# A change to a kernel

A Trainium2 kernel in raw Bass. Each change is traced through the code before it is run; then its result is given, and at the end why.

## The kernel

This version passes the check below. Parts that the changes do not touch are left out, as marked.

~~~python
from contextlib import ExitStack
import concourse.bass as bass
from concourse import mybir
ALU = mybir.AluOpType
ACT = mybir.ActivationFunctionType
AX = mybir.AxisListType
F32 = mybir.dt.float32
F32R = mybir.dt.float32r
BF16 = mybir.dt.bfloat16
U32 = mybir.dt.uint32
P = 128
EPS = 1e-5
TAKEN = 1e30
TOP = 2
def at_least(eng, sem, n):
    if not isinstance(n, int) or n > 0:
        eng.wait_ge(sem, n)
def gated_block(nc, x, xT, ctxT, g2, wqT, wkT, bq, bk, sguT, sdT, wguT, wdT, out):
    NB, L, N = x.shape
    C = ctxT.shape[1]
    D = wqT.shape[1]
    E = wguT.shape[0]
    I = sdT.shape[0]
    LT, NT, CT = L // P, N // P, C // P
    KI = [P, P, I - 2 * P]
    IT = len(KI)
    TT = NB * LT
    TOK = TT * P
    ROW = N // 2 + 2
    DST, WT = N // 2, N // 2 + 1
    GU = 2 * I + E
    REG = P + TOK
    NE = (TOK * TOP + (P - 1) * E) // P
    SLOTS = 4
    ZS = 12
    QN = NE // SLOTS
    NQ = (NE + 2) // SLOTS + 1
    last_b = NB - 1
    ORDER = [IT - 1] + list(range(IT - 1))
    xg = nc.dram_tensor("xg", (E * REG + P, ROW), U32, kind="Internal").ap()
    z = nc.dram_tensor("z", (TOP * TOK + NE * P, N), BF16, kind="Internal").ap()
    with ExitStack() as ctx:
        def sb(name, shape, dt=F32):
            return ctx.enter_context(nc.sbuf_tensor(name, shape, dt))
        def sem(name):
            return ctx.enter_context(nc.semaphore(name))
        bank = [ctx.enter_context(nc.psum_tensor(f"bank{i}", [P, 512], F32)) for i in range(8)]
        bankXT = bank[4][:, :].bitcast(BF16)
        bankHT = bank[5][:, :].bitcast(BF16)
        bq_sb = sb("bq_sb", [P, 1])
        bk_sb = sb("bk_sb", [P, 1])
        g_sb = sb("g_sb", [P, 2])
        tg = sb("tg", [P, 3])
        less_mean = sb("less_mean", [P, 1])
        ones = sb("ones", [P, P])
        ident = sb("ident", [P, P])
        identb = sb("identb", [P, P], BF16)
        tri = sb("tri", [P, P])
        half = sb("half", [P, LT])
        down_idx = sb("down_idx", [P, LT, E])
        reset = sb("reset", [P, E, LT])
        region0 = sb("region0", [P, E])
        part = sb("part", [P, 1])
# ... lines 64 to 79 left out
        rexp_sb = sb("rexp_sb", [P, LT, E + 1])
        mask = [sb(f"mask{i}", [P, LT, E]) for i in range(TOP)]
        picked = sb("picked", [P, LT, E])
        rv = [sb(f"rv{i}", [P, LT]) for i in range(3)]
        rank_of = sb("rank_of", [P, TOP, LT])
        second = sb("second", [P, TOP, LT])
        token = sb("token", [P, TT])
        tot = sb("tot", [P, E, LT])
        upto = sb("upto", [P, E, LT])
        before = sb("before", [P, E, LT])
        filled = sb("filled", [P, E + 1])
        cwg = sb("cwg", [P, TOP, LT])
        slot = sb("slot", [P, TOP, LT], U32)
        carrier = sb("carrier", [P, LT])
        cnt = sb("cnt", [P, E])
# ... lines 95 to 99 left out
        powers = sb("powers", [P, 2 * SLOTS - 1])
        epack_i = sb("epack_i", [P, NQ], U32)
        erow = sb("erow", [P, NE], U32)
        padr = sb("padr", [P, ROW], U32)
        again = sb("again", [P, NE], U32)
        sent_i = sb("sent_i", [P, SLOTS], U32)
        dest = sb("dest", [P, NE], U32)
        wt = sb("wt", [P, NE], U32)
        desti = sb("desti", [P, SLOTS], U32)
        lnb = [sb(f"lnb{c}", [P, LT, ROW], U32) for c in range(TOP)]
        warm = sb("warm", [P, 1])
        acc = sb("acc", [P, TT, N])
        KP = NT // 2
        wgu_lo = sb("wgu_lo", [P, KP, E, 2 * I], BF16)
        top = -(-nc.sbuf_base // 32) * 32
        def place(items, start):
            made = []
            for name, shape, dt in items:
                start = -(-start // 32) * 32
                made.append(nc.alloc_sbuf_tensor_at(name, shape, dt, offset=start))
                n = 1
                for d in shape[1:]:
                    n *= d
                start += n * (2 if dt == BF16 else 4)
            assert start <= nc.sbuf_usable_end, (start, nc.sbuf_usable_end)
            return made, start
        (lnT_hi, lnT_lo), lnT_end = place((
            ("lnT_hi", [P, NT, L], F32R), ("lnT_lo", [P, NT, L], F32R)), top)
        (hT_hi, hT_lo), hT_end = place((
            ("hT_hi", [P, IT, L], F32R), ("hT_lo", [P, IT, L], F32R)), lnT_end)
        (sig,), sig_end = place((("sig", [P, 2, L], F32),), hT_end)
        (sgu_hi, sgu_lo, sd_hi, sd_lo), att = place((
            ("sgu_hi", [P, NT, GU], F32R), ("sgu_lo", [P, NT, GU], F32R),
            ("sd_hi", [P, IT, N], F32R), ("sd_lo", [P, IT, N], F32R)), sig_end)
        (xT_raw, cx, wq_sb, wk_sb, q_hi, q_lo, k_hi, k_lo, prob, xT_hi, xT_lo, probT_hi, probT_lo, lnr2), _end = place((
            ("xT_raw", [P, NT, L], F32), ("cx", [P, CT, L], F32), ("wq_sb", [P, CT, D], F32), ("wk_sb", [P, CT, D], F32),
            ("q_hi", [P, L], F32R), ("q_lo", [P, L], F32R), ("k_hi", [P, L], F32R), ("k_lo", [P, L], F32R),
            ("prob", [P, LT, L], F32), ("xT_hi", [P, NT, L], F32R), ("xT_lo", [P, NT, L], F32R),
            ("probT_hi", [P, NT, L], F32R), ("probT_lo", [P, NT, L], F32R), ("lnr2", [P, LT, N], F32)), att)
        (sgu_raw,), _ = place((("sgu_raw", [P, NT, GU], F32),), top)
        (sd_raw,), _ = place((("sd_raw", [P, IT, N], F32),), lnT_end)
        (xt, xTb, hrow, hTb, sigc, ysb), c_end = place((
            ("xt", [P, SLOTS, ROW], U32), ("xTb", [P, 2, NT, P], BF16), ("hrow", [P, 2, IT * P], BF16),
            ("hTb", [P, 2, IT, P], BF16), ("sigc", [P, 2, I], F32), ("ysb", [P, SLOTS, N], BF16)), top)
        assert c_end <= lnT_end
        (zb,), z_end = place((("zb", [P, ZS, N], BF16),), lnT_end)
        assert z_end <= hT_end
        (za,), za_end = place((("za", [P, TT, N], BF16),), sig_end)
        assert za_end <= att
        (wgu_hi, wd_sb), w_end = place((
            ("wgu_hi", [P, NT - KP, E, 2 * I], BF16), ("wd_sb", [P, IT, E, N], BF16)), att)
        (epack, slot_rows, slot_sum, tf, digits, big, big2, limit, over), big_end = place((
            ("epack", [P, NQ], F32), ("slot_rows", [P, SLOTS, NQ], F32), ("slot_sum", [P, SLOTS], F32),
            ("tf", [P, NE], F32),
            ("digits", [P, NQ, 2 * SLOTS - 1], F32),
            ("big", [P, max(NE, TT), E], F32), ("big2", [P, NE, E], F32), ("limit", [P, NE], F32), ("over", [P, NE], F32)), w_end)
        assert big_end <= _end
        xtb = xt[:].rearrange("p s r -> p (s r)").bitcast(BF16).rearrange("p (s r) -> p s r", s=SLOTS)
        lnb_rows = [v[:].rearrange("p j r -> p (j r)").bitcast(BF16).rearrange("p (j r) -> p j r", j=LT)[:, :, 0:N] for v in lnb]
        def wgu(k, e, lo, n):
            return wgu_lo[:, k, e, lo:lo + n] if k < KP else wgu_hi[:, k - KP, e, lo:lo + n]
        s = {n: sem(n) for n in (
            "ctx_in w_in small_in sgu_in sd_in wgu_in wgu2_in wd_in const gates split_hi split_lo "
            "stat1 var1 rstd1 stat2 var2 rstd2 coef ln2 proj qhi qlo t2 lnThi lnTlo xThi xTlo probT probTlo eng nmax expd rden prb tp "
            "xmm x1 base lgcopy lgT lgshift rexp pick order weight rank place placed scat rowsb rowsb2 sgate sup sigd hid hhi hlo dm shared "
            "sent packed xT_in padrows padout tabs cxt xev cgu csig ch ct cev cy yev dchain pchain didx za_in zsum comb outd").split()}
        s_xl = [sem(f"xt_in{i}") for i in range(SLOTS)]
        s_yd = [sem(f"y_out{i}") for i in range(SLOTS)]
        s_zl = [sem(f"z_in{i}") for i in range(ZS)]
        X_IN = [sem(f"x_in{b}") for b in range(NB)]
        QK_BANK = [2 if b == 1 else 0 for b in range(NB)]
        CONSTS = 18 + 2 * SLOTS - 1
        block = ctx.enter_context(nc.Block())
        @block.sync
        def _(sp):
            def load_x(b):
                sp.dma_start(acc[:, LT * b:LT * (b + 1), :], x[b].rearrange("(j p) n -> p j n", p=P)).then_inc(X_IN[b], 16)
            def load_ctx(b):
                sp.dma_start(cx[:], ctxT[b].rearrange("(k p) l -> p k l", p=P)).then_inc(s["ctx_in"], 16)
            def load_xT(b):
                sp.dma_start(xT_raw[:], xT[b].rearrange("(k p) l -> p k l", p=P)).then_inc(s["xT_in"], 16)
            sp.dma_start(wq_sb[:], wqT.rearrange("(k p) d -> p k d", p=P)).then_inc(s["w_in"], 16)
            sp.dma_start(wk_sb[:], wkT.rearrange("(k p) d -> p k d", p=P)).then_inc(s["w_in"], 16)
# ... lines 183 to 192 left out
            for k in range(IT):
                sp.dma_start(sd_raw[0:KI[k], k, :], sdT[k * P:k * P + KI[k], :]).then_inc(s["sd_in"], 16)
            sp.wait_ge(s["padrows"], 1)
            for e in range(E + 1):
                sp.dma_start(xg[e * REG:e * REG + P, :], padr[:]).then_inc(s["padout"], 16)
            for b in range(1, NB):
                if b > 1:
                    sp.wait_ge(s["proj"], 2 * b)
                    load_ctx(b)
                sp.wait_ge(s["xThi"], b)
                sp.wait_ge(s["xTlo"], b)
                load_xT(b)
                load_x(b)
            sp.wait_ge(s["padout"], 16 * (E + 1))
            sp.wait_ge(s["scat"], 16 * TOP * TT)
            sp.wait_ge(s["tabs"], 1)
            sp.wait_ge(s["sup"], IT * NB)
            def load_tile(u, slot_, free):
                if free is not None:
                    sp.wait_ge(s["xev"], free)
                row = sp.value_load(erow[0:1, bass.ds(u, 1)], min_val=0, max_val=E * REG)
                sp.dma_start(xt[:, slot_, :], xg[bass.ds(row, P), :]).then_inc(s_xl[slot_], 16)
            for r in range(SLOTS):
                load_tile(r, r, None)
            with sp.Fori(1, QN) as q:
                for r in range(SLOTS):
                    load_tile(SLOTS * q + r, r, SLOTS * q + r - SLOTS + 1)
            for u in range(SLOTS * QN, NE):
                load_tile(u, u % SLOTS, u - SLOTS + 1)
            zt = z[0:TOP * TOK, :].rearrange("(c t p) n -> c p t n", c=TOP, p=P)
            sp.wait_ge(s["sent"], 1)
            sent = [sp.value_load(sent_i[0:1, r:r + 1], min_val=16, max_val=16 * len(range(r, NE, SLOTS))) for r in range(SLOTS)]
            for r in range(SLOTS):
                sp.wait_ge(s_yd[r], sent[r])
            for i in range(0, TT, LT):
                sp.dma_start(za[:, i:i + LT], zt[0, :, i:i + LT]).then_inc(s["za_in"], 16)
            sp.wait_ge(s["dm"], TT)
            for r in range(SLOTS):
                sp.wait_ge(s_yd[r], 16 * len(range(r, NE, SLOTS)))
            def store(t):
                sp.wait_ge(s["comb"], t + 1)
                sp.dma_start(out[t * P:(t + 1) * P, :], acc[:, t, :]).then_inc(s["outd"], 16)
            for t in range(TT):
                if t >= ZS:
                    store(t - ZS)
                sp.dma_start(zb[:, t % ZS], zt[1, :, t]).then_inc(s_zl[t % ZS], 16)
            for t in range(TT - ZS, TT):
                store(t)
            sp.wait_ge(s["outd"], 16 * TT)
        @block.gpsimd
        def _(pool):
# ... lines 244 to 250 left out
            pool.wait_ge(s["const"], 4)
            nc.gpsimd.tensor_copy(identb[:], ident[:]).then_inc(s["const"], 1)
            def iota(t, pattern, base, mult=0):
                nc.gpsimd.iota(t, pattern, base=base, channel_multiplier=mult,
                               allow_small_or_imprecise_dtypes=True).then_inc(s["const"], 1)
            iota(down_idx[:], [[0, LT], [-1, E]], E)
            iota(region0[:], [[REG, E]], P)
            iota(filled[:], [[REG, E + 1]], P)
            nc.gpsimd.memset(less_mean[:], -1.0 / N).then_inc(s["const"], 1)
            iota(part[:], [[0, 1]], 0, 1)
            for i in range(2 * SLOTS - 1):
                nc.gpsimd.memset(powers[:, i:i + 1], float(E ** i)).then_inc(s["const"], 1)
            iota(token[:], [[P, TT]], 0, 1)
            iota(unused_at[:], [[P, NE]], TOP * TOK, 1)
            iota(fill_at[:], [[P, TT]], 0)
            iota(tile_no[:], [[1, SLOTS * NQ]], 0)
            iota(tile_row[:], [[P, NE]], P)
            nc.gpsimd.memset(etab[:], 0.0).then_inc(s["const"], 1)
            nc.gpsimd.memset(reset[:, :, 1:LT], 1.0).then_inc(s["const"], 1)
            nc.gpsimd.memset(reset[:, :, 0:1], 0.0).then_inc(s["const"], 1)
            nc.gpsimd.memset(padr[:], 0).then_inc(s["padrows"], 1)
            chain = [0]
            def link(ins):
                chain[0] += 1
                ins.then_inc(s["pchain"], 1)
                pool.wait_ge(s["pchain"], chain[0])
            def gate(c):
                return tg[:, c:c + 1].to_broadcast([P, LT])
            def factor1(b):
                pool.wait_ge(s["var1"], b + 1)
                link(nc.gpsimd.tensor_tensor(rs[0][:], ve[0][:], half[:], ALU.pow))
                nc.gpsimd.tensor_tensor(rs[0][:], rs[0][:], gate(0), ALU.mult).then_inc(s["rstd1"], 1)
            def factors2(b):
                pool.wait_ge(s["var2"], b + 1)
                nc.gpsimd.tensor_tensor(rs[1][:], ve[1][:], half[:], ALU.pow).then_inc(s["rstd2"], 1)
                pool.wait_ge(s["rstd2"], b + 1)
                if b:
                    pool.wait_ge(s["base"], LT * b)
                link(nc.gpsimd.tensor_tensor(grow[:], rs[1][:], gate(1), ALU.mult))
                link(nc.gpsimd.tensor_tensor(grow[:], grow[:], ones[:, 0:LT], ALU.add))
                link(nc.gpsimd.tensor_tensor(drop[:], rs[1][:], gate(2), ALU.mult))
                nc.gpsimd.tensor_tensor(drop[:], drop[:], mv[1][:, :, 0], ALU.mult).then_inc(s["coef"], 1)
            def x_low(b):
                pool.wait_ge(s["xThi"], b + 1)
                at_least(pool, s["xmm"], LT * b)
                nc.gpsimd.tensor_tensor(xT_lo[:], xT_raw[:], xT_hi[:].bitcast(F32), ALU.subtract).then_inc(s["xTlo"], 1)
            pool.wait_ge(s["gates"], 2)
# ... lines 298 to 300 left out
            nc.gpsimd.tensor_tensor(sgu_lo[:], sgu_raw[:], sgu_hi[:].bitcast(F32), ALU.subtract).then_inc(s["split_lo"], 1)
            for k in range(KP):
                pool.dma_start(wgu_lo[:, k], wguT[:, k * P:(k + 1) * P, :].rearrange("e p i -> p e i")).then_inc(s["wgu_in"], 16)
            def down_low():
                for k in range(IT):
                    pool.wait_ge(s["split_hi"], 2 + k)
                    nc.gpsimd.tensor_tensor(sd_lo[0:KI[k], k, :], sd_raw[0:KI[k], k, :], sd_hi[0:KI[k], k, :].bitcast(F32),
                                            ALU.subtract).then_inc(s["split_lo"], 1)
            def hidden_low(b, c):
                n = IT * b + c
                m = KI[ORDER[c]]
                pool.wait_ge(s["hhi"], n + 1)
                nc.gpsimd.tensor_tensor(hT_lo[0:m, ORDER[c], :], sig[0:m, n % 2, :], hT_hi[0:m, ORDER[c], :].bitcast(F32),
                                        ALU.subtract).then_inc(s["hlo"], 1)
            def scatter(b, c):
                pool.wait_ge(s["order"], TOP * (b + 1))
                pool.wait_ge(s["placed"], b + 1)
                pool.wait_ge(s["weight"], b + 1)
                link(nc.gpsimd.tensor_copy(lnb[c][:].bitcast(F32)[:, :, WT], cwg[:, c, :]))
                pool.wait_ge(s[("rowsb", "rowsb2")[c]], b + 1)
                for j in range(LT):
                    nc.gpsimd.indirect_dma_start(
                        out=xg, out_offset=bass.IndirectOffsetOnAxis(ap=slot[:, c, j:j + 1], axis=0),
                        in_=lnb[c][:, j, :], in_offset=None).then_inc(s["scat"], 16)
            for b in range(NB):
                if b == last_b:
                    pool.wait_ge(s["tp"], TT)
                    pool.wait_ge(s["eng"], TT)
                    for k in range(KP, NT):
                        pool.dma_start(wgu_hi[:, k - KP], wguT[:, k * P:(k + 1) * P, :].rearrange("e p i -> p e i")).then_inc(s["wgu2_in"], 16)
                factors2(b)
# ... lines 332 to 338 left out
                if b:
                    pool.wait_ge(s["scat"], 16 * TOP * LT * b)
                nc.gpsimd.tensor_copy(lnb_rows[0], lnr2[:]).then_inc(s["rowsb"], 1)
                if b == 0:
                    down_low()
                    pool.wait_ge(s["padout"], 16 * (E + 1))
                if b < last_b:
                    x_low(b + 1)
# ... lines 347 to 355 left out
            def send(u, r, q):
                pool.wait_ge(s["yev"], u + 1)
                if q is not None:
                    pool.wait_ge(s_yd[r], 16 * q)
                if isinstance(u, int) and u >= SLOTS * QN:
                    nc.gpsimd.indirect_dma_start(
                        out=z, out_offset=bass.IndirectOffsetOnAxis(ap=dest[:, u:u + 1], axis=0),
                        in_=ysb[:, r, :], in_offset=None).then_inc(s_yd[r], 16)
                    return
                nc.gpsimd.tensor_copy(desti[:, r:r + 1], dest[:, bass.ds(u, 1)]).then_inc(s["didx"], 1)
                pool.wait_ge(s["didx"], u + 1)
                nc.gpsimd.tensor_tensor(carrier[:], half[:], half[:], ALU.add)
                nc.gpsimd.indirect_dma_start(
                    out=z, out_offset=bass.IndirectOffsetOnAxis(ap=desti[:, r:r + 1], axis=0),
                    in_=ysb[:, r, :], in_offset=None).then_inc(s_yd[r], 16)
            for r in range(SLOTS):
                send(r, r, None)
# ... lines 373 to 378 left out
        def _(pe):
            def turn(src, n):
                for k in range(NT):
                    mm = pe.transpose(bank[4 + n % 2][:, k * P:(k + 1) * P], src[:, k * P:(k + 1) * P], ident[:])
                return mm
            def three(dst, a_hi, a_lo, b_hi, b_lo, first, last_):
                pe.matmul(dst, a_lo, b_hi, start=first, stop=False)
                pe.matmul(dst, a_hi, b_lo, start=False, stop=False)
                return pe.matmul(dst, a_hi, b_hi, start=False, stop=last_)
            def project(b, n):
                w = (wq_sb, wk_sb)[n]
                pe.wait_ge(s["ctx_in"], 16 * (b + 1))
                if b > 1:
                    pe.wait_ge(s["hid"], IT * (b - 2) + 2)
                for k in range(CT):
                    mm = pe.matmul(bank[QK_BANK[b] + n][:, :], w[:, k, :], cx[:, k, :], start=(k == 0), stop=(k == CT - 1))
                mm.then_inc(s["proj"], 1)
            def energy(b, j):
                if j < 2:
                    pe.wait_ge(s["qlo"], 2 * (b + 1))
                    if b == 1:
                        pe.wait_ge(s["expd"], LT)
                else:
                    pe.wait_ge(s["expd"], LT * b + j - 1)
                tok = slice(j * P, (j + 1) * P)
                three(bank[j % 2][:, :], q_hi[:, tok], q_lo[:, tok], k_hi[:], k_lo[:], True, True).then_inc(s["eng"], 1)
            def turn_prob(b, j):
                pe.wait_ge(s["prb"], LT * b + j + 1)
                if j >= 2:
                    pe.wait_ge(s["probTlo"], LT * b + j - 1)
                elif b:
                    pe.wait_ge(s["lnTlo"], LT * (b - 1) + j + 3)
                turn(prob[:, j], j).then_inc(s["tp"], 1)
            def mix(b):
                pe.wait_ge(s["probTlo"], LT * (b + 1))
                pe.wait_ge(s["xTlo"], b + 1)
                for j in range(LT):
                    if j >= 2:
                        pe.wait_ge(s["x1"], LT * b + j - 1)
                    elif b:
                        pe.wait_ge(s["place"], b)
                    for k in range(NT):
                        mm = three(bank[6 + j % 2][:, :], xT_hi[:, k, j * P:(j + 1) * P], xT_lo[:, k, j * P:(j + 1) * P],
                                   probT_hi[:, k, :], probT_lo[:, k, :], k == 0, k == NT - 1)
                    mm.then_inc(s["xmm"], 1)
            def turn_ln2(b, j):
                pe.wait_ge(s["ln2"], LT * b + j + 1)
                if j >= 2:
                    pe.wait_ge(s["lnTlo"], LT * b + j - 1)
                else:
                    pe.wait_ge(s["probTlo"], LT * b + j + 3)
                turn(lnr2[:, j], j).then_inc(s["t2"], 1)
            def turn_logits(b):
                pe.wait_ge(s["lgcopy"], b + 1)
                if b:
                    pe.wait_ge(s["shared"], LT * b)
                else:
                    pe.wait_ge(s["x1"], LT)
                for j in range(LT):
                    mm = pe.transpose(bank[7][:, j * E:(j + 1) * E], lgT[:, j * P:(j + 1) * P], ident[0:E, 0:E])
                mm.then_inc(s["lgT"], 1)
            def rank(b):
                pe.wait_ge(s["pick"], b + 1)
                sel = picked[:].rearrange("p j e -> p (j e)")
                pe.matmul(bank[6][:, 0:LT * E], tri[:], sel, start=True, stop=True)
                pe.matmul(bank[6][:, LT * E:2 * LT * E], ones[:], sel, start=True, stop=True).then_inc(s["rank"], 1)
            def wide_shared(b, c, half_):
                n = IT * b + c
                row = ORDER[c]
# ... lines 448 to 457 left out
                else:
                    pe.wait_ge(s[free], IT * b + 1)
                o_ = half_ * I + row * P
                for k in range(NT):
                    if c == 0 and half_ == 0 and k == NT // 2:
                        turn_logits(b)
                    mm = three(bank[pair + half_][0:m, :], sgu_hi[:, k, o_:o_ + m], sgu_lo[:, k, o_:o_ + m],
                               lnT_hi[:, k, :], lnT_lo[:, k, :], k == 0, k == NT - 1)
                mm.then_inc(s[done], 1)
            def down(b, j, parts=range(IT)):
                if b == 0 and j == 0:
# ... lines 469 to 475 left out
                else:
                    pe.wait_ge(s["place"], b + 1)
                tok = slice(j * P, (j + 1) * P)
                for c in parts:
                    pe.wait_ge(s["hlo"], IT * b + c + 1)
                    k = ORDER[c]
                    m = KI[k]
                    mm = three(bank[6 + j % 2][:, :], hT_hi[0:m, k, tok], hT_lo[0:m, k, tok],
                               sd_hi[0:m, k, :], sd_lo[0:m, k, :], c == 0, c == IT - 1)
                if parts[-1] == IT - 1:
                    mm.then_inc(s["dm"], 1)
            pe.wait_ge(s["w_in"], 16 * 2)
            project(0, 0)
# ... lines 489 to 498 left out
            for b in range(NB):
# ... lines 500 to 510 left out
                elif more:
# ... lines 512 to 524 left out
                    energy(b + 1, 3)
                else:
                    down(b - 1, 0)
                    down(b - 1, 1)
# ... lines 529 to 540 left out
                    turn_prob(b + 1, 0)
                    turn_prob(b + 1, 1)
                wide_shared(b, 2, 0)
                if more:
                    turn_prob(b + 1, 2)
                    turn_prob(b + 1, 3)
                wide_shared(b, 2, 1)
            for parts in (range(IT - 1), range(IT - 1, IT)):
                for j in range(2):
                    down(last_b, j, parts)
            for j in range(2, LT):
                down(last_b, j)
            def experts(q):
                w = pe.value_load(epack_i[0:1, bass.ds(q, 1)], min_val=0, max_val=E ** (2 * SLOTS - 1) - 1)
                return [(w // E ** i) % E for i in range(2 * SLOTS - 1)]
            def rows_in(u, r, q):
                pe.wait_ge(s_xl[r], 16 * (q + 1))
                at_least(pe, s["xev"], u)
                for k in range(NT):
                    mm = pe.transpose(bankXT[:, k * P:(k + 1) * P], xtb[:, r, k * P:(k + 1) * P], identb[:])
                mm.then_inc(s["cxt"], 1)
            def wide(u, v, e):
                pe.wait_ge(s["xev"], u + 1)
                at_least(pe, s["ch"], u - 1)
                for half_ in range(2):
                    for k in range(NT):
                        mm = pe.matmul(bank[2 * v + half_][:, 0:I], xTb[:, v, k, :], wgu(k, bass.ds(e, 1), half_ * I, I),
                                       start=(k == 0), stop=(k == NT - 1))
                mm.then_inc(s["cgu"], 1)
            def turn_hidden(u, v):
                pe.wait_ge(s["ch"], u + 1)
                at_least(pe, s["cev"], u)
                for k in range(IT):
                    mm = pe.transpose(bankHT[:, k * P:(k + 1) * P], hrow[:, v, k * P:(k + 1) * P], identb[:])
                mm.then_inc(s["ct"], 1)
            def narrow(u, v, e):
                if isinstance(u, int) and u == 0:
                    pe.wait_ge(s["shared"], TT)
                pe.wait_ge(s["cev"], u + 1)
                at_least(pe, s["yev"], u - 1)
                for k in range(IT):
                    mm = pe.matmul(bank[6 + v][:, :], hTb[0:KI[k], v, k, :], wd_sb[0:KI[k], k, bass.ds(e, 1), :],
                                   start=(k == 0), stop=(k == IT - 1))
                mm.then_inc(s["cy"], 1)
            def step(q, r, ids):
                u = SLOTS * q + r
                known = isinstance(u, int)
                if not known or 2 <= u <= NE + 1:
                    turn_hidden(u - 2, r % 2)
                if not known or u >= 3:
                    narrow(u - 3, (r - 3) % 2, ids[r])
                if not known or u + 1 < NE:
                    rows_in(u + 1, (r + 1) % SLOTS, q + 1 if r == SLOTS - 1 else q)
                if not known or u < NE:
                    wide(u, r % 2, ids[r + SLOTS - 1])
            pe.wait_ge(s["lnTlo"], TT)
            rows_in(0, 0, 0)
            pe.wait_ge(s["hid"], IT * NB)
            pe.wait_ge(s["packed"], 1)
            pe.wait_ge(s["wgu_in"], 16 * KP)
            pe.wait_ge(s["wgu2_in"], 16 * (NT - KP))
            pe.wait_ge(s["wd_in"], 16 * IT)
            for q in range(2):
                ids = experts(q)
                for r in range(SLOTS):
                    step(q, r, ids)
            with pe.Fori(2, QN) as q:
                ids = experts(q)
                for r in range(SLOTS):
                    step(q, r, ids)
            for u in range(SLOTS * QN, NE + 3):
                if u % SLOTS == 0:
                    ids = experts(u // SLOTS)
                step(u // SLOTS, u % SLOTS, ids)
            pe.wait_ge(s["yev"], NE)
            pe.wait_ge(s["za_in"], 16 * NB)
            for t in range(TT):
                pe.wait_ge(s_zl[t % ZS], 16 * (t // ZS + 1))
                at_least(pe, s["comb"], t - 3)
                pe.matmul(bank[t % 4][:, :], identb[:], za[:, t, :], start=True, stop=False)
                pe.matmul(bank[t % 4][:, :], identb[:], zb[:, t % ZS, :], start=False, stop=True).then_inc(s["zsum"], 1)
        @block.scalar
        def _(act):
            def leave(dst, n, done):
                act.copy(dst, bank[4 + n % 2][:, :].rearrange("p (k l) -> p k l", k=NT)).then_inc(s[done], 1)
            def qk(b):
                at_least(act, s["eng"], LT * b)
                for n, (dst, bias) in enumerate(((q_hi, bq_sb), (k_hi, bk_sb))):
                    act.wait_ge(s["proj"], 2 * b + n + 1)
                    act.activation(dst[:], bank[QK_BANK[b] + n][:, :], ACT.Identity, bias=bias[:]).then_inc(s["qhi"], 1)
            def x_high(b):
                act.wait_ge(s["xT_in"], 16 * (b + 1))
                at_least(act, s["xmm"], LT * b)
                act.copy(xT_hi[:], xT_raw[:]).then_inc(s["xThi"], 1)
            def soft(b, j):
                act.wait_ge(s["nmax"], LT * b + j + 1)
                at_least(act, s["tp"], LT * b)
                act.activation(prob[:, j, :], bank[j % 2][:, :], ACT.Exp, bias=nmx[:, j:j + 1],
                               accum_out=den[:, j:j + 1]).then_inc(s["expd"], 1)
            def normalise(b, j):
                act.wait_ge(s["rden"], LT * b + j + 1)
                act.activation(prob[:, j, :], prob[:, j, :], ACT.Identity, bias=less_mean[:],
                               scale=rden[:, j:j + 1]).then_inc(s["prb"], 1)
            def rows_again(b):
                act.wait_ge(s["ln2"], LT * (b + 1))
                at_least(act, s["scat"], 16 * TOP * LT * b)
                act.copy(lnb_rows[1], lnr2[:]).then_inc(s["rowsb2"], 1)
            def prob_high(b, j):
                at_least(act, s["xmm"], LT * b)
                act.wait_ge(s["tp"], LT * b + j + 1)
                leave(probT_hi[:, :, j * P:(j + 1) * P], j, "probT")
            def ln2_high(b, j):
                if b == 0:
                    act.wait_ge(s["split_lo"], 1)
                at_least(act, s["sup"], IT * b)
                act.wait_ge(s["t2"], LT * b + j + 1)
                leave(lnT_hi[:, :, j * P:(j + 1) * P], j, "lnThi")
            def gate_shared(b, c):
                n = IT * b + c
                m = KI[ORDER[c]]
                act.wait_ge(s["sgate"], n + 1)
                at_least(act, s["hlo"], n - 1)
                act.activation(sig[0:m, n % 2, :], bank[0 if c == 1 else 2][0:m, :], ACT.Sigmoid).then_inc(s["sigd"], 1)
            def hidden_high(b, c):
                n = IT * b + c
                m = KI[ORDER[c]]
                act.wait_ge(s["hid"], n + 1)
                at_least(act, s["dm"], LT * b)
                if n == 0:
                    act.wait_ge(s["split_lo"], 1 + IT)
                act.copy(hT_hi[0:m, ORDER[c], :], sig[0:m, n % 2, :]).then_inc(s["hhi"], 1)
            def logits_out(b):
                m = KI[IT - 1]
                act.wait_ge(s["sup"], IT * b + 1)
                at_least(act, s["lgT"], b)
                act.copy(lgT[:], bank[3][m:m + E, :]).then_inc(s["lgcopy"], 1)
            def add_ln2(b, j):
                act.wait_ge(s["coef"], b + 1)
                act.wait_ge(s["ln2"], LT * (b + 1))
                t = LT * b + j
                act.activation(acc[:, t, :], acc[:, t, :], ACT.Identity, bias=drop[:, j:j + 1],
                               scale=grow[:, j:j + 1]).then_inc(s["base"], 1)
# ... lines 683 to 750 left out
            def sigmoid(u, v):
                act.wait_ge(s["cgu"], u + 1)
                at_least(act, s["ch"], u - 1)
                act.activation(sigc[:, v, :], bank[2 * v][:, 0:I], ACT.Sigmoid).then_inc(s["csig"], 1)
            def hidden_out(u, v):
                act.wait_ge(s["ct"], u + 1)
                at_least(act, s["cy"], u - 1)
                act.copy(hTb[:, v], bankHT[:, 0:IT * P].rearrange("p (k l) -> p k l", k=IT)).then_inc(s["cev"], 1)
            def step(q, r):
                u = SLOTS * q + r
                known = isinstance(u, int)
                if not known or 1 <= u <= NE:
                    sigmoid(u - 1, (r - 1) % 2)
                if not known or 2 <= u <= NE + 1:
                    hidden_out(u - 2, r % 2)
# ... lines 766 to 773 left out
        def _(dve):
            V = nc.vector
            chain = [0]
            def link(ins):
                chain[0] += 1
                ins.then_inc(s["dchain"], 1)
                dve.wait_ge(s["dchain"], chain[0])
            def statistics(rows, n, b, j):
                link(V.bn_stats(out=st[n][:, j, :], in_=rows))
                V.bn_aggr(out=mv[n][:, j, :], in_=st[n][:, j, :]).then_inc(s[f"stat{n + 1}"], 1)
            def variance(n, b):
                dve.wait_ge(s[f"stat{n + 1}"], LT * (b + 1))
                V.tensor_scalar(ve[n][:], mv[n][:, :, 1], EPS, None, ALU.add).then_inc(s[f"var{n + 1}"], 1)
            def ln1_stats(b, j):
                dve.wait_ge(X_IN[b], 16)
                statistics(acc[:, LT * b + j, :], 0, b, j)
            def qk_low(b):
                for n, (dst, hi, bias) in enumerate(((q_lo, q_hi, bq_sb), (k_lo, k_hi, bk_sb))):
                    dve.wait_ge(s["qhi"], 2 * b + n + 1)
                    V.scalar_tensor_tensor(out=dst[:], in0=bank[QK_BANK[b] + n][:, :], scalar=bias[:], in1=hi[:].bitcast(F32),
                                           op0=ALU.add, op1=ALU.subtract).then_inc(s["qlo"], 1)
            def row_max(b, j):
                dve.wait_ge(s["eng"], LT * b + j + 1)
                V.tensor_reduce(nmx[:, j:j + 1], bank[j % 2][:, :], AX.X, ALU.max, negate=True).then_inc(s["nmax"], 1)
            def over_sum(b, j):
                dve.wait_ge(s["expd"], LT * b + j + 1)
                at_least(dve, s["prb"], LT * b)
                V.reciprocal(rden[:, j:j + 1], den[:, j:j + 1]).then_inc(s["rden"], 1)
# ... lines 802 to 830 left out
            def low(dst, hi, b, done_hi, done_lo, j):
                tok = slice(j * P, (j + 1) * P)
                dve.wait_ge(s[done_hi], LT * b + j + 1)
                V.tensor_tensor(dst[:, :, tok], bank[4 + j % 2][:, :].rearrange("p (k l) -> p k l", k=NT),
                                hi[:, :, tok].bitcast(F32), ALU.subtract).then_inc(s[done_lo], 1)
            def prob_low(b, j):
                at_least(dve, s["xmm"], LT * b)
                low(probT_lo, probT_hi, b, "probT", "probTlo", j)
            def ln2_low(b, j):
                at_least(dve, s["sup"], IT * b)
                if b == 0:
                    dve.wait_ge(s["split_lo"], 1)
                low(lnT_lo, lnT_hi, b, "lnThi", "lnTlo", j)
            def over_e(v):
                return v.rearrange("p (j a) -> p j a", a=1).to_broadcast([P, v.shape[1], E])
            def choose(b):
# ... lines 847 to 862 left out
                if b:
                    dve.wait_ge(s["scat"], 16 * TOP * LT * b)
                for c in range(TOP):
                    link(V.tensor_tensor(second[:, c, :], rank_of[:, c, :], rank_of[:, 1 - c, :], ALU.is_lt))
                    V.scalar_tensor_tensor(out=lnb[c][:, :, DST], in0=second[:, c, :], scalar=float(TOK),
                                           in1=token[:, LT * b:LT * (b + 1)], op0=ALU.mult, op1=ALU.add).then_inc(s["order"], 1)
            def weights(b):
                dve.wait_ge(s["rexp"], b + 1)
                link(V.tensor_reduce(rv[0][:], rexp_sb[:, :, 0:E], AX.X, ALU.add))
                link(V.reciprocal(rv[1][:], rv[0][:]))
                link(V.tensor_scalar(cwg[:, 0, :], rv[1][:], tg[:, 1:2], None, ALU.mult))
                V.tensor_tensor(cwg[:, 1, :], cwg[:, 0, :], rexp_sb[:, :, E], ALU.mult).then_inc(s["weight"], 1)
            def places(b):
# ... lines 876 to 884 left out
                V.tensor_tensor(ra[0][:], bank[6][:, 0:LT * E].rearrange("p (j e) -> p j e", e=E),
                                before[:].rearrange("p e j -> p j e"), ALU.add).then_inc(s["place"], 1)
                dve.wait_ge(s["place"], b + 1)
                for c in range(TOP):
                    link(V.tensor_tensor(ra[2][:], mask[c][:], ra[0][:], ALU.mult))
# ... lines 890 to 895 left out
            def tables_tiles():
                link(V.tensor_tensor(cnt[:], filled[:, 0:E], region0[:], ALU.subtract))
                link(V.tensor_tensor(ahead[:], filled[:, 1:E + 1], filled[:, 0:E], ALU.subtract))
                parts = big[:].rearrange("p t e -> p (t e)")[:, 0:E * TT].rearrange("p (e j) -> p e j", e=E)
                link(V.tensor_tensor(parts, cnt[:].rearrange("p (e a) -> p e a", a=1).to_broadcast([P, E, TT]),
                                     fill_at[:].rearrange("p (a j) -> p a j", a=1).to_broadcast([P, E, TT]), ALU.is_gt))
                link(V.tensor_reduce(ntile[:], parts, AX.X, ALU.add))
                link(V.tensor_tensor_scan(tend[:], ones[:, 0:E], ntile[:], 0.0, ALU.mult, ALU.add))
                link(V.tensor_scalar(skip[:], ntile[:], -float(P), float(REG), ALU.mult, ALU.add))
                link(V.tensor_tensor(start, over_e(tile_no[:, 0:NE]), across(tend), ALU.is_ge))
            def tables_limits():
                link(V.tensor_tensor(big2[:], start, across(ahead), ALU.mult))
                link(V.tensor_reduce(limit[:], big2[:], AX.X, ALU.add))
                link(V.tensor_scalar(limit[:], limit[:], filled[:, 0:1], -float(P), ALU.add, ALU.add))
            def tables_rows():
                link(V.tensor_tensor(big2[:], start, across(skip), ALU.mult))
                link(V.tensor_reduce(tf[:], big2[:], AX.X, ALU.add))
                link(V.tensor_tensor(tf[:], tf[:], tile_row[:], ALU.add))
                V.tensor_tensor(erow[:], tf[:], limit[:], ALU.min).then_inc(s["tabs"], 1)
            def tables_again():
                link(V.tensor_tensor(over[:], tf[:], limit[:], ALU.subtract))
                link(V.scalar_tensor_tensor(out=again[:], in0=over[:], scalar=part[:], in1=unused_at[:],
                                            op0=ALU.is_gt, op1=ALU.mult))
            def tables_experts():
                link(V.tensor_reduce(tf[:], start, AX.X, ALU.add))
                link(V.tensor_scalar(etab[:, SLOTS:SLOTS + NE], tf[:], float(E - 1), None, ALU.min))
                steps = etab[:].rearrange("p (q r) -> p q r", r=SLOTS)
                mine = powers[:].rearrange("p (a i) -> p a i", a=1)
                V.tensor_tensor(digits[:, :, 0:SLOTS - 1], steps[:, 0:NQ, 1:SLOTS],
                                mine[:, :, 0:SLOTS - 1].to_broadcast([P, NQ, SLOTS - 1]), ALU.mult)
                link(V.tensor_tensor(digits[:, :, SLOTS - 1:], steps[:, 1:NQ + 1, :],
                                     mine[:, :, SLOTS - 1:].to_broadcast([P, NQ, SLOTS]), ALU.mult))
                link(V.tensor_reduce(epack[:], digits[:], AX.X, ALU.add))
                V.tensor_copy(epack_i[:], epack[:]).then_inc(s["packed"], 1)
            def tables_sent():
                link(V.tensor_scalar(slot_rows[:], tile_no[:].rearrange("p (q r) -> p r q", r=SLOTS), tend[:, E - 2:E - 1], None, ALU.is_lt))
                link(V.tensor_reduce(slot_sum[:], slot_rows[:], AX.X, ALU.add))
                V.tensor_scalar(sent_i[:], slot_sum[:], 1.0, 16.0, ALU.max, ALU.mult).then_inc(s["sent"], 1)
            def shared_hidden(b, c):
                n = IT * b + c
                m = KI[ORDER[c]]
                dve.wait_ge(s["sigd"], n + 1)
                dve.wait_ge(s["sup"], n + 1)
                V.tensor_tensor(sig[0:m, n % 2, :], sig[0:m, n % 2, :], bank[1 if c == 1 else 3][0:m, :], ALU.mult).then_inc(s["hid"], 1)
            def hidden_low_last(c):
                n = IT * last_b + c
                k = ORDER[c]
                m = KI[k]
                dve.wait_ge(s["hhi"], n + 1)
                dve.wait_ge(s["hlo"], n)
                V.tensor_tensor(hT_lo[0:m, k, :], sig[0:m, n % 2, :], hT_hi[0:m, k, :].bitcast(F32),
                                ALU.subtract).then_inc(s["hlo"], 1)
            def shared_out(b, j):
                t = LT * b + j
                dve.wait_ge(s["dm"], t + 1)
                dve.wait_ge(s["base"], t + 1)
                V.scalar_tensor_tensor(out=acc[:, t, :], in0=bank[6 + j % 2][:, :], scalar=tg[:, 1:2],
                                       in1=acc[:, t, :], op0=ALU.mult, op1=ALU.add).then_inc(s["shared"], 1)
# ... lines 954 to 974 left out
            for b in range(NB):
# ... lines 976 to 982 left out
                if b == 0:
# ... lines 984 to 988 left out
                    row_max(1, 3)
                else:
                    if more:
                        ln2_low(b, 0)
                        shared_out(b - 1, 0)
                    else:
                        shared_out(b - 1, 0)
                        ln2_low(b, 0)
# ... lines 997 to 1020 left out
                if more:
                    for j in range(LT):
                        prob_low(b + 1, j)
                else:
                    hidden_low_last(0)
                    tables_tiles()
                    hidden_low_last(1)
                    tables_limits()
                shared_hidden(b, 2)
            hidden_low_last(2)
            link(V.memset(hrow[:, :, I:IT * P], 0.0))
            tables_rows()
            shared_out(last_b, 0)
            shared_out(last_b, 1)
            tables_again()
            tables_experts()
            shared_out(last_b, 2)
            tables_sent()
            def rows_out(u, r):
                dve.wait_ge(s["cxt"], u + 1)
                at_least(dve, s["cgu"], u - 1)
                V.tensor_tensor(dest[:, bass.ds(u, 1)], xt[:, r, DST:DST + 1], again[:, bass.ds(u, 1)], ALU.max)
                V.tensor_copy(wt[:, bass.ds(u, 1)], xt[:, r, WT:WT + 1])
                V.tensor_copy(xTb[:, r % 2], bankXT[:, 0:N].rearrange("p (k l) -> p k l", k=NT)).then_inc(s["xev"], 1)
            def hidden(u, v):
                dve.wait_ge(s["csig"], u + 1)
                at_least(dve, s["ct"], u - 1)
                V.tensor_tensor(hrow[:, v, 0:I], sigc[:, v, :], bank[2 * v + 1][:, 0:I], ALU.mult).then_inc(s["ch"], 1)
            def result(u, v, slot_, q):
                dve.wait_ge(s["cy"], u + 1)
                if not isinstance(q, int) or q > 0:
                    dve.wait_ge(s_yd[slot_], 16 * q)
                V.tensor_scalar(ysb[:, slot_, :], bank[6 + v][:, :], wt[:, bass.ds(u, 1)].bitcast(F32), None,
                                ALU.mult).then_inc(s["yev"], 1)
            def step(q, r):
                u = SLOTS * q + r
                known = isinstance(u, int)
                if not known or 1 <= u <= NE:
                    hidden(u - 1, (r - 1) % 2)
                if not known or 3 <= u:
                    result(u - 3, (r - 3) % 2, (r - 3) % SLOTS, q if r == 3 else q - 1)
                if not known or u + 1 < NE:
                    rows_out(u + 1, (r + 1) % SLOTS)
            rows_out(0, 0)
            shared_out(last_b, 3)
            for q in range(2):
                for r in range(SLOTS):
                    step(q, r)
            with dve.Fori(2, QN) as q:
                for r in range(SLOTS):
                    step(q, r)
            for u in range(SLOTS * QN, NE + 3):
                step(u // SLOTS, u % SLOTS)
            for t in range(TT):
                dve.wait_ge(s["zsum"], t + 1)
                V.tensor_tensor(acc[:, t, :], bank[t % 4][:, :], acc[:, t, :], ALU.add).then_inc(s["comb"], 1)
def kernel(x, ctx_1024, g_xattn, g_ffn, L0_xattn_Wq, L0_xattn_bq, L0_xattn_Wk, L0_xattn_bk, L0_ffn_router_w,
           L0_ffn_shared_gate, L0_ffn_shared_up, L0_ffn_shared_down, L0_ffn_w_gate, L0_ffn_w_up, L0_ffn_w_down):
    import numpy as np
# ... lines 1080 to 1082 left out
    T = lambda a: np.asarray(a).swapaxes(-1, -2)
# ... lines 1084 to 1092 left out
    args = [nc.dram_tensor(n, a.shape, mb.dt.from_np(a.dtype), kind="ExternalInput").ap() for n, a in arrays.items()]
    shape = np.asarray(x).shape
    o = nc.dram_tensor("out", (shape[0] * shape[1], shape[2]), mb.dt.float32, kind="ExternalOutput").ap()
# ... lines 1096 to 1099 left out
~~~

## The check

Each version is built for the chip and then run in the instruction-level simulator with its race detector on. The run must end, and the outputs must be finite and agree with the reference within bounds. A version can fail by a data race, a semaphore race, a deadlock, NaN or inf, wrong values, a read of memory that it has not written, or a refusal by the build. The simulator fills memory that was never written with NaN and refuses most reads of bytes that still belong to an earlier tile.

## Change 1, to the kernel above

~~~diff
--- before.py
+++ after.py
@@ -26,8 +26,9 @@
     IT = len(KI)
     TT = NB * LT
     TOK = TT * P
-    ROW = N // 2 + 2
+    ROW = N // 2 + 8
     DST, WT = N // 2, N // 2 + 1
+    META = 2
     GU = 2 * I + E
     REG = P + TOK
     NE = (TOK * TOP + (P - 1) * E) // P
@@ -38,6 +39,7 @@
     last_b = NB - 1
     ORDER = [IT - 1] + list(range(IT - 1))
     xg = nc.dram_tensor("xg", (E * REG + P, ROW), U32, kind="Internal").ap()
+    xg_rows = xg.bitcast(BF16)
     z = nc.dram_tensor("z", (TOP * TOK + NE * P, N), BF16, kind="Internal").ap()
     with ExitStack() as ctx:
         def sb(name, shape, dt=F32):
@@ -45,7 +47,6 @@
         def sem(name):
             return ctx.enter_context(nc.semaphore(name))
         bank = [ctx.enter_context(nc.psum_tensor(f"bank{i}", [P, 512], F32)) for i in range(8)]
-        bankXT = bank[4][:, :].bitcast(BF16)
         bankHT = bank[5][:, :].bitcast(BF16)
         bq_sb = sb("bq_sb", [P, 1])
         bk_sb = sb("bk_sb", [P, 1])
@@ -138,8 +139,8 @@
             ("probT_hi", [P, NT, L], F32R), ("probT_lo", [P, NT, L], F32R), ("lnr2", [P, LT, N], F32)), att)
         (sgu_raw,), _ = place((("sgu_raw", [P, NT, GU], F32),), top)
         (sd_raw,), _ = place((("sd_raw", [P, IT, N], F32),), lnT_end)
-        (xt, xTb, hrow, hTb, sigc, ysb), c_end = place((
-            ("xt", [P, SLOTS, ROW], U32), ("xTb", [P, 2, NT, P], BF16), ("hrow", [P, 2, IT * P], BF16),
+        (xm, xTb, hrow, hTb, sigc, ysb), c_end = place((
+            ("xm", [P, SLOTS, META], U32), ("xTb", [P, SLOTS, NT, P], BF16), ("hrow", [P, 2, IT * P], BF16),
             ("hTb", [P, 2, IT, P], BF16), ("sigc", [P, 2, I], F32), ("ysb", [P, SLOTS, N], BF16)), top)
         assert c_end <= lnT_end
         (zb,), z_end = place((("zb", [P, ZS, N], BF16),), lnT_end)
@@ -154,7 +155,6 @@
             ("digits", [P, NQ, 2 * SLOTS - 1], F32),
             ("big", [P, max(NE, TT), E], F32), ("big2", [P, NE, E], F32), ("limit", [P, NE], F32), ("over", [P, NE], F32)), w_end)
         assert big_end <= _end
-        xtb = xt[:].rearrange("p s r -> p (s r)").bitcast(BF16).rearrange("p (s r) -> p s r", s=SLOTS)
         lnb_rows = [v[:].rearrange("p j r -> p (j r)").bitcast(BF16).rearrange("p (j r) -> p j r", j=LT)[:, :, 0:N] for v in lnb]
         def wgu(k, e, lo, n):
             return wgu_lo[:, k, e, lo:lo + n] if k < KP else wgu_hi[:, k - KP, e, lo:lo + n]
@@ -162,8 +162,9 @@
             "ctx_in w_in small_in sgu_in sd_in wgu_in wgu2_in wd_in const gates split_hi split_lo "
             "stat1 var1 rstd1 stat2 var2 rstd2 coef ln2 proj qhi qlo t2 lnThi lnTlo xThi xTlo probT probTlo eng nmax expd rden prb tp "
             "xmm x1 base lgcopy lgT lgshift rexp pick order weight rank place placed scat rowsb rowsb2 sgate sup sigd hid hhi hlo dm shared "
-            "sent packed xT_in padrows padout tabs cxt xev cgu csig ch ct cev cy yev dchain pchain didx za_in zsum comb outd").split()}
-        s_xl = [sem(f"xt_in{i}") for i in range(SLOTS)]
+            "sent packed xT_in padrows padout tabs cxt xev cgu csig ch ct cev cy yev dchain pchain rowpads didx za_in zsum comb outd").split()}
+        s_xl = [sem(f"xTb_in{i}") for i in range(SLOTS)]
+        s_ml = [sem(f"xm_in{i}") for i in range(SLOTS)]
         s_yd = [sem(f"y_out{i}") for i in range(SLOTS)]
         s_zl = [sem(f"z_in{i}") for i in range(ZS)]
         X_IN = [sem(f"x_in{b}") for b in range(NB)]
@@ -209,9 +210,11 @@
             sp.wait_ge(s["sup"], IT * NB)
             def load_tile(u, slot_, free):
                 if free is not None:
-                    sp.wait_ge(s["xev"], free)
+                    sp.wait_ge(s["xev"], 2 * free)
+                    sp.wait_ge(s["cgu"], free)
                 row = sp.value_load(erow[0:1, bass.ds(u, 1)], min_val=0, max_val=E * REG)
-                sp.dma_start(xt[:, slot_, :], xg[bass.ds(row, P), :]).then_inc(s_xl[slot_], 16)
+                sp.dma_start_transpose(xTb[:, slot_], xg_rows[bass.ds(row, P), 0:N]).then_inc(s_xl[slot_], 16)
+                sp.dma_start(xm[:, slot_, :], xg[bass.ds(row, P), DST:DST + META]).then_inc(s_ml[slot_], 16)
             for r in range(SLOTS):
                 load_tile(r, r, None)
             with sp.Fori(1, QN) as q:
@@ -268,6 +271,8 @@
             nc.gpsimd.memset(etab[:], 0.0).then_inc(s["const"], 1)
             nc.gpsimd.memset(reset[:, :, 1:LT], 1.0).then_inc(s["const"], 1)
             nc.gpsimd.memset(reset[:, :, 0:1], 0.0).then_inc(s["const"], 1)
+            for c in range(TOP):
+                nc.gpsimd.memset(lnb[c][:, :, WT + 1:ROW], 0).then_inc(s["rowpads"], 1)
             nc.gpsimd.memset(padr[:], 0).then_inc(s["padrows"], 1)
             chain = [0]
             def link(ins):
@@ -313,6 +318,8 @@
                 nc.gpsimd.tensor_tensor(hT_lo[0:m, ORDER[c], :], sig[0:m, n % 2, :], hT_hi[0:m, ORDER[c], :].bitcast(F32),
                                         ALU.subtract).then_inc(s["hlo"], 1)
             def scatter(b, c):
+                if b == 0 and c == 0:
+                    pool.wait_ge(s["rowpads"], TOP)
                 pool.wait_ge(s["order"], TOP * (b + 1))
                 pool.wait_ge(s["placed"], b + 1)
                 pool.wait_ge(s["weight"], b + 1)
@@ -553,18 +560,13 @@
             def experts(q):
                 w = pe.value_load(epack_i[0:1, bass.ds(q, 1)], min_val=0, max_val=E ** (2 * SLOTS - 1) - 1)
                 return [(w // E ** i) % E for i in range(2 * SLOTS - 1)]
-            def rows_in(u, r, q):
+            def wide(u, r, q, e):
+                v = r % 2
                 pe.wait_ge(s_xl[r], 16 * (q + 1))
-                at_least(pe, s["xev"], u)
-                for k in range(NT):
-                    mm = pe.transpose(bankXT[:, k * P:(k + 1) * P], xtb[:, r, k * P:(k + 1) * P], identb[:])
-                mm.then_inc(s["cxt"], 1)
-            def wide(u, v, e):
-                pe.wait_ge(s["xev"], u + 1)
                 at_least(pe, s["ch"], u - 1)
                 for half_ in range(2):
                     for k in range(NT):
-                        mm = pe.matmul(bank[2 * v + half_][:, 0:I], xTb[:, v, k, :], wgu(k, bass.ds(e, 1), half_ * I, I),
+                        mm = pe.matmul(bank[2 * v + half_][:, 0:I], xTb[:, r, k, :], wgu(k, bass.ds(e, 1), half_ * I, I),
                                        start=(k == 0), stop=(k == NT - 1))
                 mm.then_inc(s["cgu"], 1)
             def turn_hidden(u, v):
@@ -589,12 +591,9 @@
                     turn_hidden(u - 2, r % 2)
                 if not known or u >= 3:
                     narrow(u - 3, (r - 3) % 2, ids[r])
-                if not known or u + 1 < NE:
-                    rows_in(u + 1, (r + 1) % SLOTS, q + 1 if r == SLOTS - 1 else q)
                 if not known or u < NE:
-                    wide(u, r % 2, ids[r + SLOTS - 1])
+                    wide(u, r, q, ids[r + SLOTS - 1])
             pe.wait_ge(s["lnTlo"], TT)
-            rows_in(0, 0, 0)
             pe.wait_ge(s["hid"], IT * NB)
             pe.wait_ge(s["packed"], 1)
             pe.wait_ge(s["wgu_in"], 16 * KP)
@@ -1036,12 +1035,10 @@
             tables_experts()
             shared_out(last_b, 2)
             tables_sent()
-            def rows_out(u, r):
-                dve.wait_ge(s["cxt"], u + 1)
-                at_least(dve, s["cgu"], u - 1)
-                V.tensor_tensor(dest[:, bass.ds(u, 1)], xt[:, r, DST:DST + 1], again[:, bass.ds(u, 1)], ALU.max)
-                V.tensor_copy(wt[:, bass.ds(u, 1)], xt[:, r, WT:WT + 1])
-                V.tensor_copy(xTb[:, r % 2], bankXT[:, 0:N].rearrange("p (k l) -> p k l", k=NT)).then_inc(s["xev"], 1)
+            def rows_out(u, r, q):
+                dve.wait_ge(s_ml[r], 16 * (q + 1))
+                V.tensor_tensor(dest[:, bass.ds(u, 1)], xm[:, r, 0:1], again[:, bass.ds(u, 1)], ALU.max).then_inc(s["xev"], 1)
+                V.tensor_copy(wt[:, bass.ds(u, 1)], xm[:, r, 1:2]).then_inc(s["xev"], 1)
             def hidden(u, v):
                 dve.wait_ge(s["csig"], u + 1)
                 at_least(dve, s["ct"], u - 1)
@@ -1060,8 +1057,8 @@
                 if not known or 3 <= u:
                     result(u - 3, (r - 3) % 2, (r - 3) % SLOTS, q if r == 3 else q - 1)
                 if not known or u + 1 < NE:
-                    rows_out(u + 1, (r + 1) % SLOTS)
-            rows_out(0, 0)
+                    rows_out(u + 1, (r + 1) % SLOTS, q + 1 if r == SLOTS - 1 else q)
+            rows_out(0, 0, 0)
             shared_out(last_b, 3)
             for q in range(2):
                 for r in range(SLOTS):
~~~

### Trace

1. The diff, hunk by hunk.
   - Sizes: `ROW` goes from `N // 2 + 2` to `N // 2 + 8`; `META = 2` is new.
   - `xg_rows = xg.bitcast(BF16)` is a second view of DRAM `xg`; `bankXT` (bank 4) goes.
   - `xt` becomes `xm [P, SLOTS, META]`; `xTb` grows from 2 to `SLOTS` buffers; `xtb` goes.
   - Semaphores: `rowpads` and four `s_ml` are new; the four `s_xl` are renamed.
   - `load_tile`: waits on `xev` at `2 * free` and `cgu` at `free`, one transposing DMA into `xTb[:, slot_]`, one plain DMA into `xm`.
   - Pool: two memsets of `lnb[c][:, :, WT + 1:ROW]`, and a wait in `scatter`.
   - PE: `rows_in` goes; `wide` waits on `s_xl[r]` and reads `xTb[:, r, k, :]`.
   - DVE: `rows_out` waits on `s_ml[r]`, loses the `xTb` copy, and increments `xev` twice.

2. Shapes. Banks are 512 fp32 wide and `leave` reshapes one to k = NT by 128, so N = 512 and NT = 4. Energies fill a bank with L columns, so L = 512 and LT = 4. `ROW` is 264 words, 1056 bytes, or 528 bf16. DST = 256 and WT = 257, so the bf16 data is bytes 0 to 1023 and the two tags are bytes 1024 to 1031. `xg_rows[..., 0:N]` covers exactly the data, and `DST:DST + META` exactly the tags. 1056 is 33 × 32, so every row starts on a 32-byte boundary relative to the tensor.

3. Are the widened rows wholly written before DRAM receives them? Columns 258 to 263 of `lnb` are set by the new memsets, columns 0 to 255 by `lnb_rows`, 256 by `order`, 257 by the Pool copy. `scatter` waits for `rowpads` at TOP = 2 when b = 0 and c = 0; two memsets increment it once each. The calls are in left-out lines. Even were c = 1 called first, `scatter` waits for `pchain` after its linked copy, an increment by a Pool instruction later in the queue than the memsets. The natural order c = 0 first is not printed. `padr[:]` is memset at full width. Nothing reads the pads of `lnb` in SBUF except the scatter.

4. Space. `lnb` grows by 2 × 4 × 24 = 192 bytes and `padr` by 24, which the rounding of starts to 32 bytes absorbs, so `top` moves by 192 bytes; the total depends on dimensions that are not printed. In the overlay, `xt` used 4 × 258 × 4 = 4128 bytes and `xTb` 2048. Now `xm` uses 32 and `xTb` 4096, so `c_end` falls by 2048 relative to `top`, and `assert c_end <= lnT_end` still holds. The `z_end` and `za_end` assertions are relative and do not move. `_end` moves by the same 192 bytes.

5. Is the transposing DMA legal? The Trainium skill, on DMA transpose, asks for HWDGE issue, an SBUF destination, a 2-byte dtype, a partition dimension in multiples of 16, and 32-byte alignment. The issuer is `sp`, the dtype BF16, the row count 128. `place` rounds starts to 32, `xm` takes 32 bytes, and each slot is 4 × 128 × 2 = 1024 bytes, so all four destinations are aligned. The source is [128, 512] and the destination [128, 4, 128]. The block reading gives `xTb[p, k, l] = x[l, 128k + p]`, which is what the removed per-k transposes produced and what `wgu(k, ...)` expects. How the builder maps a 3-D destination is not shown; this remains an open risk, not a finding.

6. Do two transpose streams meet? The skill warns that transposes from different streams corrupt one another silently. All printed transposing DMAs come from `sp`; the Pool DMAs are plain or indirect without transpose. A transpose beside ordinary DMAs is stated to need nothing. Closed for the printed lines.

7. What held the bytes of the new `xTb`? It sits at `top + 32` to `top + 4128`, inside `lnT_hi`, nearly the range the old `xt` had. `sp` waits for `sup` at `IT * NB` before the first load, so the last PE read of `lnT` is complete, and those reads followed `lnTlo`. `hrow` moves to about `top + 4128`, still in `lnT_hi`; its memset follows `shared_hidden(b, 2)`, which waits for `sup` at IT × NB. The others remain inside the `lnT` pair and are written later still. `sgu_raw` is consumed before `split_lo` releases `lnT` writes.

8. Slot reuse. Loads 0 to 3 have `free = None`. Load 4 has free = 1: `xev >= 2` means both tag reads of tile 0 are complete, `cgu >= 1` means `wide(0)` is complete. Load 11 (q = 2, r = 3) has free = 8: `xev >= 16`, `cgu >= 8`, so tile 7, the last user of slot 3, is finished in both buffers. The tail call passes `u - SLOTS + 1`, the same rule. Can `xev >= 2 * free` be met by anything else? Each `rows_out` adds exactly two, in DVE order.

9. Load semaphores. PE waits `s_xl[r]` at 16(q + 1); tile 11 asks for 48 on slot 3, after tiles 3, 7 and 11. DVE `step(q, 3)` passes q + 1 for slot 0, so tile 4 from step 3 (q = 0) asks 32 on `s_ml[0]`; tiles 0 and 4 give 32. Load 8 is issued only after tile 4 has been consumed, so no two DMAs are in flight on one semaphore. The skill's warning about shared DMA semaphores is therefore met.

10. PE no longer waits for `xev`. What then orders the `wt[:, n]` write before `result(n)` on the same DVE, where the skill says the drain does not secure a read? DVE issues `rows_out(n)` before `hidden(n)`. `result(n)` waits for `cy` n + 1; `narrow(n)` waits for `cev` n + 1, `hidden_out(n)` for `ct` n + 1, `turn_hidden(n)` for `ch` n + 1, which `hidden(n)` increments. For n = 0: `rows_out(0)`, then `hidden(0)` in step 1, then `result(0)` in step 3. That chain closes the question, and `yev` extends it to Pool's read of `dest`. The two ops inside `rows_out` touch different outputs and only read `xm`.

11. PSUM. `wide(0)` and `wide(1)` write banks 0 to 3; PE has waited for `hid` at `IT * NB`, covering gate and up reads, and `turn_logits` waited for `lgcopy` for bank 3. `wide(u)` waits for `ch` u − 1, so `hidden(u - 2)` has read its pair, and that read followed `csig`. Bank 5 is still covered by `pe.wait_ge(s["lnTlo"], TT)`; banks 6 and 7 by `shared` and `yev`. Bank 4 is idle.

12. Could it deadlock? DVE now meets `rows_out(0)` before `shared_out(last_b, 3)` with a wait on load 0, which needs `tabs`, `scat`, `padout` and `sup`. DVE has passed `tables_rows` by then, and `sup` needs no later DVE work, since `shared_hidden(b, 2)` already waited for its final value. In a middle trip, DVE step 9 waits for load 10, which needs `cgu >= 7` and `xev >= 14`: `wide(6)` and `rows_out(6)`. `wide(6)` needs `ch >= 5`, from DVE step 5. No cycle. At the end `u + 1 < NE` and `u < NE` stop both consumers at tile NE − 1. `cxt` has no printed waiter left.

13. DRAM bounds and contents: `row` is at most E × REG, plus 128 rows equals the row count of `xg`. `sp` waits for `padout` and all of `scat` before reading, and `limit` keeps tiles in filled or padded rows. The tag DMA has a contiguous last dimension of two words.

14. Weighing: no printed line yields a race, hang or unwritten read. The riskiest access is the transposing DMA into a reused `xTb` slot, closed by `sp.wait_ge(s["cgu"], free)` and by PE's wait on `s_xl[r]`. The remaining doubt is whether the builder accepts the [128, 512] to [128, 4, 128] form with a runtime row and takes it in block order. The forecast is a pass.

Verdict before the run: it passes the check (chance of passing: 80 in 100).

### Result

The version passed the check. It also gave the right result on a Trainium2 chip.

## Why change 1 passed

A near version read memory that it had not written, or went out of bounds:

~~~text
RuntimeError: Attempt to read data for sbuf tensor lnb0 (id: 74) accessed memory that's partially uninitialized
~~~

From that version to this one:

~~~diff
--- before.py
+++ after.py
@@ -163,5 +163,5 @@
             "stat1 var1 rstd1 stat2 var2 rstd2 coef ln2 proj qhi qlo t2 lnThi lnTlo xThi xTlo probT probTlo eng nmax expd rden prb tp "
             "xmm x1 base lgcopy lgT lgshift rexp pick order weight rank place placed scat rowsb rowsb2 sgate sup sigd hid hhi hlo dm shared "
-            "sent packed xT_in padrows padout tabs cxt xev cgu csig ch ct cev cy yev dchain pchain didx za_in zsum comb outd").split()}
+            "sent packed xT_in padrows padout tabs cxt xev cgu csig ch ct cev cy yev dchain pchain rowpads didx za_in zsum comb outd").split()}
         s_xl = [sem(f"xTb_in{i}") for i in range(SLOTS)]
         s_ml = [sem(f"xm_in{i}") for i in range(SLOTS)]
@@ -272,4 +272,6 @@
             nc.gpsimd.memset(reset[:, :, 1:LT], 1.0).then_inc(s["const"], 1)
             nc.gpsimd.memset(reset[:, :, 0:1], 0.0).then_inc(s["const"], 1)
+            for c in range(TOP):
+                nc.gpsimd.memset(lnb[c][:, :, WT + 1:ROW], 0).then_inc(s["rowpads"], 1)
             nc.gpsimd.memset(padr[:], 0).then_inc(s["padrows"], 1)
             chain = [0]
@@ -317,4 +319,6 @@
                                         ALU.subtract).then_inc(s["hlo"], 1)
             def scatter(b, c):
+                if b == 0 and c == 0:
+                    pool.wait_ge(s["rowpads"], TOP)
                 pool.wait_ge(s["order"], TOP * (b + 1))
                 pool.wait_ge(s["placed"], b + 1)
~~~

The place most easily broken is the widened row. `ROW = N // 2 + 8` makes each row 264 words. `lnb_rows` writes columns 0 to 255, `order` writes 256, and the linked Pool copy writes 257. Columns 258 to 263 of `lnb` have no other printed writer. `scatter` nevertheless sends whole rows with `in_=lnb[c][:, j, :]`.

`nc.gpsimd.memset(lnb[c][:, :, WT + 1:ROW], 0).then_inc(s["rowpads"], 1)` fills those six words for both `c`. `pool.wait_ge(s["rowpads"], TOP)` makes the first scatter wait for both completions.

The near version lacks those lines. Its message says that a read of `lnb0` met memory "partially uninitialized". The message does not name the instruction; likely it is the first scatter of `lnb[0]`. A version with the memsets but without the wait is not run.

The deciding rule, that a DMA may read only written bytes, comes from the check and the message. In the kernel before the change, `ROW` ended at column 257, so there was no pad.

The new transposing DMA writes a reused `xTb` slot. `sp.wait_ge(s["cgu"], free)` holds it until `wide` has read the old tile, and `pe.wait_ge(s_xl[r], 16 * (q + 1))` holds the next read until it has landed.

The trace in hindsight. The forecast was right. Step 3 decided it: it counted columns 258 to 263 and named the memsets and the wait that the near version lacks. Steps 8 to 10 closed slot reuse, load counts and the `wt` chain. Step 14 ranked the transposing DMA as the riskiest access, while the near version failed on the pads. Step 3 found the order of the `scatter` calls in left-out lines but did not need it, since the `pchain` wait covers either order, and step 5 left the builder's mapping of the three-dimensional destination open. The passing run and the right result on the chip settle that the transposing DMA is accepted and gives the block order that `wide` needs.

To carry over. When a change pads a row that is sent whole by a DMA, list the writer of every column of the source tile, pads included, and find the semaphore wait that puts each writer before the first send.
